# A change to a kernel

A Trainium2 kernel in Tile for eight cores. Each change is traced through the code before it is run; then its result is given, and at the end why.

## The inputs

From the reference program:

~~~python
kernel_name = 'mk_macaron_d1_jaxref_r8_1eaaf5'
_drawn_inputs = setup_float32
def setup_float32(seed: int=0):
    np.random.seed(seed)
    _w = jnp.asarray
    def _L0_attn_setup():
        import jax, jax.numpy as jnp
        import numpy as np
        key = jax.random.key(0)
        ks = jax.random.split(key, 5)
        Bsz, T, d = (8, 256, 128)
        x = jax.random.normal(ks[0], (Bsz, T, d), dtype=jnp.float32)
        W_in = jax.random.normal(ks[1], (d, d), dtype=jnp.float32) * (1.0 / np.sqrt(d))
        b_in = jnp.zeros((d,), dtype=jnp.float32)
        log_A = -jnp.ones((d,), dtype=jnp.float32)
        B_vec = jax.random.normal(ks[2], (d,), dtype=jnp.float32) * 0.05
        C = jax.random.normal(ks[3], (d, d), dtype=jnp.float32) * 0.05
        D = jnp.zeros((d,), dtype=jnp.float32)
        return {'x': x, 'W_in': W_in, 'b_in': b_in, 'log_A': log_A, 'B_vec': B_vec, 'C': C, 'D': D}
    _L0_attn_in = _L0_attn_setup()
    def _L0_ffn_setup():
        import jax, jax.numpy as jnp
        import numpy as np
        NUM_EXPERTS = 8
        EXPERT_CAPACITY = 2.0
        key = jax.random.key(0)
        k1, k2, k3, k4 = jax.random.split(key, 4)
        B, T, C, H, E = (4, 512, 128, 512, NUM_EXPERTS)
        x = jax.random.normal(k1, (B, T, C), jnp.float32)
        gate_w = jax.random.normal(k2, (C, E), jnp.float32) * 0.02
        w1 = jax.random.normal(k3, (E, C, H), jnp.float32) * 0.02
        w2 = jax.random.normal(k4, (E, H, C), jnp.float32) * 0.02
        return {'x': x, 'gate_w': gate_w, 'w1': w1, 'w2': w2}
    _L0_ffn_in = _L0_ffn_setup()
    _d = {'L0_attn_x': _L0_attn_in['x'], 'L0_attn_W_in': _L0_attn_in['W_in'], 'L0_attn_b_in': _L0_attn_in['b_in'], 'L0_attn_log_A': _L0_attn_in['log_A'], 'L0_attn_B_vec': _L0_attn_in['B_vec'], 'L0_attn_C': _L0_attn_in['C'], 'L0_attn_D': _L0_attn_in['D'], 'L0_ffn_gate_w': _L0_ffn_in['gate_w'], 'L0_ffn_w1': _L0_ffn_in['w1'], 'L0_ffn_w2': _L0_ffn_in['w2']}
    _x0 = _d['L0_attn_x']
    _d['L0_attn_x'] = jax.random.normal(jax.random.fold_in(jax.random.key(0), 1), (16, 256, 128), dtype=_x0.dtype)
    del _x0
    return _d
def setup_float32(seed=0):
    import zlib
    import numpy as np
    out = dict(_drawn_inputs(seed))
    spreads = {'L0_attn_b_in': (0.0, 2.0), 'L0_attn_log_A': (-1.0, 0.6), 'L0_attn_D': (0.0, 0.1)}
    factors = {'L0_ffn_gate_w': 5.288, 'L0_ffn_w1': 4.719, 'L0_ffn_w2': 4.641}
    for name, (base, spread) in spreads.items():
        noise = np.random.default_rng([zlib.crc32(name.encode()), seed]).standard_normal(out[name].shape)
        drawn = base * np.exp(spread * noise) if base else spread * noise
        out[name] = jnp.asarray(drawn.astype(out[name].dtype))
    for name, factor in factors.items():
        out[name] = (out[name] * factor).astype(out[name].dtype)
    return out
def setup_inputs():
    return {k: jnp.asarray(v).astype(jnp.bfloat16) for k, v in setup_float32(0).items()}
~~~

## The kernel

This version passes the check below.

~~~python
import numpy as np
import ml_dtypes
from concourse import bass, mybir
from concourse.masks import make_identity
from concourse.libnrt import ArmIdentity, get_dma_mask_from_physical
F32 = mybir.dt.float32
BF16 = mybir.dt.bfloat16
ALU = mybir.AluOpType
ACT = mybir.ActivationFunctionType
AX = mybir.AxisListType
P = 128
E = 8
K = 64
H = 512
EPS = 1e-5
BIG = 256.0
ND = 2
W = P + E
def input_shard_spec():
    return {"L0_attn_x": (("core_a", "core_b", "hbm"), None, None)}
def _constants(nc):
    bf = ml_dtypes.bfloat16
    ident = np.eye(P, dtype=np.float32)
    strict = np.triu(np.ones((P, P), np.float32), 1)
    slots = np.broadcast_to(np.repeat(np.arange(K, dtype=np.float32) - BIG, 2), (P, 2 * K))
    c2 = np.concatenate([strict, strict + ident, strict - BIG * ident, slots], 1).astype(bf)
    return nc.inline_tensor(c2, name="c2")
def kernel(tc, ins, outs):
    nc = tc.nc
    x_in = ins["L0_attn_x"]
    out = outs[0]
    c2_d = _constants(nc)
    arms = [ArmIdentity(k, n=512) for k in range(512)]
    at = {(k // 128, arm.logical): arm.pa for k, arm in enumerate(arms)}
    with (
        tc.tile_pool(name="const", bufs=1) as const,
        tc.tile_pool(name="work", bufs=2) as work,
        tc.tile_pool(name="small", bufs=2) as small,
        tc.tile_pool(name="hbuf", bufs=4) as hbuf,
        tc.tile_pool(name="hdense", bufs=ND) as hdense,
        tc.tile_pool(name="acc", bufs=1, space=bass.MemoryType.PSUM) as acc,
        tc.tile_pool(name="ps", bufs=6, space=bass.MemoryType.PSUM) as ps,
    ):
        def psum(shape, dt=F32):
            return ps.tile(shape, dt, name="t", tag="t")
        def warm(n, cols=256, after=None):
            w = psum([P, 512])
            for _ in range(n):
                mm = nc.tensor.matmul(w[:, 0:cols], lhsT=junk[:, 0:P], rhs=junk[:, 0:cols], start=True, stop=True)
                if after is not None:
                    tc.add_manual_dep(mm.ins, after.ins.name, mybir.DependencyInfo(
                        mybir.DependencyClass.Sync, mybir.DependencyReason.DATA), reason="pace")
        order = tc.manual_schedule(engines={
            mybir.EngineType.PE, mybir.EngineType.Activation, mybir.EngineType.DVE, mybir.EngineType.Pool})
        order.__enter__()
        xb = const.tile([P, 2, 2, P], BF16, name="xb")
        nc.sync.dma_start(out=xb[:], in_=x_in.rearrange("b (p j) c -> p b j c", j=2))
        gate_b = const.tile([P, E], BF16, name="gate_b")
        nc.scalar.dma_start(out=gate_b[:], in_=ins["L0_ffn_gate_w"][:, :])
        nc.scalar.preload_act_table_set("natural_log_exp_and_others")
        w1 = const.tile([P, E, H], BF16, name="w1")
        w2 = const.tile([P, E, 2, 2 * W], BF16, name="w2")
        w2t = const.tile([P, 1, E * H], BF16, name="w2t")
        def load_w1(lo, hi):
            nc.sync.dma_start(out=w1[:, lo:hi, :], in_=ins["L0_ffn_w1"][lo:hi].rearrange("e c h -> c e h"))
        def load_w2(lo, hi):
            nc.sync.dma_start(
                out=w2[:, lo:hi, :, E:2 * W - E].rearrange("p e q n -> p (e q) n"),
                in_=ins["L0_ffn_w2"][lo:hi].rearrange("e h c -> (e h) c").rearrange(
                    "(r p i) c -> p r (i c)", p=P, i=2))
        load_w1(0, ND)
        load_w2(0, ND)
        vec_b = const.tile([P, 3], BF16, name="vec_b")
        for i, n in enumerate(("L0_attn_log_A", "L0_attn_B_vec", "L0_attn_D")):
            nc.gpsimd.dma_start(out=vec_b[:, i:i + 1], in_=ins[n].rearrange("(p o) -> p o", o=1))
        cmat = const.tile([P, P], BF16, name="cmat")
        nc.gpsimd.dma_start(out=cmat[:], in_=ins["L0_attn_C"][:, :])
        nc.sync.dma_start_transpose(out=w2t[:], in_=ins["L0_ffn_w2"].rearrange("e h c -> (e h) c"))
        c2 = const.tile([P, 4 * P], BF16, name="c2")
        nc.sync.dma_start(out=c2[:], in_=c2_d[:, :])
        load_w1(ND, E)
        load_w2(ND, E)
        win = const.tile([P, P], BF16, name="win")
        nc.sync.dma_start(out=win[:], in_=ins["L0_attn_W_in"][:, :])
        brow = const.tile([1, P], BF16, name="brow")
        nc.sync.dma_start(out=brow[:], in_=ins["L0_attn_b_in"].rearrange("(o p) -> o p", o=1))
        junk = const.tile([P, 512], BF16, name="junk")
        nc.vector.memset(junk[:], 0.0)
        ident_f = const.tile([P, P], F32, name="ident_f")
        make_identity(nc, ident_f[:])
        ident_t = const.tile([P, P], BF16, name="ident_t")
        nc.vector.tensor_copy(ident_t[:], ident_f[:])
        ident_b = ident_t[:]
        center_t = const.tile([P, P], BF16, name="center_t")
        nc.vector.tensor_scalar(out=center_t[:], in0=ident_f[:], scalar1=1.0 / P, scalar2=None, op0=ALU.subtract)
        center_b = center_t[:]
        strict_b = c2[:, 0:P]
        incl_b = c2[:, P:2 * P]
        self_b = c2[:, 2 * P:3 * P]
        slots_b = c2[:, 3 * P:4 * P]
        ones_b = const.tile([P, 256], BF16, name="ones_b")
        nc.gpsimd.memset(ones_b[:], 1.0)
        eps = const.tile([P, 1], F32, name="eps")
        nc.gpsimd.memset(eps[:], EPS)
        every = const.tile([P, 7, 2, 256], BF16, name="every")
        xa = [acc.tile([P, 512], F32, name=f"xa{b}") for b in range(2)]
        xrow = [xa[b][:, 0:2 * (W + E)].rearrange("p (j n) -> p j n", j=2) for b in range(2)]
        xacc = [xrow[b][:, :, E:W] for b in range(2)]
        scores = [xrow[b][:, :, 0:E] for b in range(2)]
        chunks = [(j, b) for j in range(2) for b in range(2)]
        gate_f = const.tile([P, E], F32, name="gate_f")
        gate_hl = const.tile([P, 2, E], BF16, name="gate_hl")
        def slot(c):
            return 2 * (c % 2) + c // 2
        class Stats:
            def __init__(self):
                self.st = small.tile([P, 4, 6], F32, name="st")
                self.mv = small.tile([P, 4, 2], F32, name="mv")
                self.ln = small.tile([P, 4], F32, name="lnv")
                self.rstd = small.tile([P, 4], F32, name="rstd")
            def moments(self, chunk, cs):
                for c in cs:
                    nc.vector.bn_stats(out=self.st[:, slot(c), :], in_=chunk(*chunks[c]))
                for c in cs:
                    nc.vector.bn_aggr(out=self.mv[:, slot(c), :], in_=self.st[:, slot(c), :])
            def scale(self, cs):
                nc.scalar.activation(out=self.ln[:, cs], in_=self.mv[:, cs, 1], func=ACT.Ln, bias=eps[:, 0:1])
                nc.scalar.activation(out=self.rstd[:, cs], in_=self.ln[:, cs], func=ACT.Exp, scale=-0.5)
        def ffn(layer):
            stats = Stats()
            mx = small.tile([P, 4], F32, name="mx")
            mx_b = mx[:].rearrange("p (j b) -> p b j", j=2)
            z = small.tile([P, 4, E], F32, name="z")
            z_j = z[:].rearrange("p (j b) e -> p j b e", j=2)
            def top(b):
                nc.vector.tensor_reduce(out=mx_b[:, b], in_=scores[b], axis=AX.X, op=ALU.max)
            n, lo = (W + E, 0) if layer == 0 else (P, E)
            def w1_part(e, i):
                at_ = 256 * (i // 2) + i % 2
                return w1[:, e, at_:at_ + 255:2]
            def w2_part(e, i):
                if layer == 0:
                    at_ = W * (i % 2)
                    return slice(E * (i % 2), E * (i % 2) + W), w2[:, e, i // 2, at_:at_ + W]
                at_ = E + P * (i % 2)
                return slice(E, W), w2[:, e, i // 2, at_:at_ + P]
            if layer == 0:
                chunk = lambda j, b: xb[:, b, j, :]
                warm(8)
                g_ps = psum([P, E])
                xt_ps = [psum([P, 2, P], BF16), psum([P, 2, P], BF16)]
                for c, (j, b) in enumerate(chunks):
                    nc.tensor.transpose(xt_ps[j][:, b, :], chunk(j, b), ident_b)
                    if c == 1:
                        nc.tensor.matmul(g_ps[:], lhsT=center_b, rhs=gate_b[:], start=True, stop=True)
                for b in range(2):
                    for j in range(2):
                        nc.tensor.matmul(xacc[b][:, j, :], lhsT=ident_b, rhs=xb[:, b, j, :],
                                         start=j == 0, stop=True, skip_group_check=True)
                warm(1)
                xt = work.tile([P, 2, 2, P], BF16, name="xt0")
                nc.scalar.copy(gate_hl[:, 0, :], g_ps[:])
                nc.scalar.copy(gate_f[:], g_ps[:])
                nc.scalar.copy(xt[:, 0], xt_ps[0][:])
                nc.scalar.copy(xt[:, 1], xt_ps[1][:])
                stats.moments(chunk, range(4))
                nc.vector.tensor_tensor(out=gate_hl[:, 1, :], in0=gate_f[:], in1=gate_hl[:, 0, :], op=ALU.subtract)
                stats.scale(slice(0, 4))
                for c, (j, b) in enumerate(chunks):
                    for i in range(2):
                        nc.tensor.matmul(xrow[b][:, j, 0:E], lhsT=xt[:, j, b, :], rhs=gate_hl[:, i, :],
                                         start=False, stop=i == 1, skip_group_check=True)
                warm(8)
            else:
                chunk = lambda j, b: xacc[b][:, j, :]
                for b in range(2):
                    stats.moments(chunk, (b, 2 + b))
                    stats.scale(slice(2 * b, 2 * b + 2))
                    top(b)
            mv, rstd = stats.mv, stats.rstd
            xnb = work.tile([P, 4, P], BF16, name="xnb")
            if layer == 1:
                nmr = small.tile([P, 2], F32, name="nmr")
                nc.gpsimd.tensor_tensor(out=nmr[:], in0=mv[:, 0:2, 0], in1=rstd[:, 0:2], op=ALU.mult)
                nc.gpsimd.tensor_scalar(out=nmr[:], in0=nmr[:], scalar1=-1.0, scalar2=None, op0=ALU.mult)
            def normalize(c):
                nc.vector.tensor_scalar(
                    out=xnb[:, c, :], in0=chunk(*chunks[c]), scalar1=mv[:, slot(c), 0:1],
                    scalar2=rstd[:, slot(c):slot(c) + 1], op0=ALU.subtract, op1=ALU.mult)
            def normalize_act(c):
                nc.scalar.activation(out=xnb[:, c, :], in_=chunk(*chunks[c]), func=ACT.Identity,
                                     bias=nmr[:, slot(c):slot(c) + 1], scale=rstd[:, slot(c):slot(c) + 1])
            if layer == 0:
                for b in range(2):
                    top(b)
            for b in range(2):
                nc.vector.tensor_tensor(
                    out=z[:].rearrange("p (j b) e -> p b j e", j=2)[:, b], in0=scores[b],
                    in1=mx_b[:, b].unsqueeze(2).to_broadcast([P, 2, E]), op=ALU.subtract)
            nc.vector.tensor_tensor(
                out=z_j, in0=z_j,
                in1=rstd[:].rearrange("p (b j) -> p j b", b=2).unsqueeze(3).to_broadcast([P, 2, 2, E]), op=ALU.mult)
            normalize(layer)
            if layer == 1:
                normalize_act(0)
            nc.scalar.activation(out=z[:], in_=z[:], func=ACT.Exp)
            if layer == 1:
                normalize_act(2)
            else:
                nc.scalar.activation(out=a_pos[:], in_=vec_b[:, 0:1], func=ACT.Exp)
            nc.scalar.preload_act_table_set("gelu_and_others")
            sm = small.tile([P, 4], F32, name="sm")
            nc.vector.tensor_reduce(out=sm[:], in_=z[:], axis=AX.X, op=ALU.add)
            nc.vector.reciprocal(out=sm[:], in_=sm[:])
            p = small.tile([P, 4, E], F32, name="p")
            nc.vector.tensor_tensor(
                out=p[:], in0=z[:], in1=sm[:].unsqueeze(2).to_broadcast([P, 4, E]), op=ALU.mult)
            for c in (1, 2) if layer == 0 else (3,):
                normalize(c)
            pb = small.tile([P, 4, E], BF16, name="pb")
            nc.gpsimd.tensor_scalar(out=pb[:], in0=p[:], scalar1=0.5, scalar2=None, op0=ALU.mult)
            pt_ps = psum([32, P])
            nc.tensor.transpose(pt_ps[:], p[:].rearrange("p c e -> p (c e)"), ident_f[:])
            pt = small.tile([32, P], F32, name="pt")
            v = small.tile([32, K + 1], F32, name="v")
            nc.gpsimd.memset(v[:, 0:1], BIG)
            xt = work.tile([P, 4, P], BF16, name="xnt")
            first = (0, 1, 2, 3) if layer == 0 else (1, 0, 2, 3)
            hd = [hdense.tile([P, 4, 4, P], BF16, name="hd") for _ in range(ND)]
            yd = [hdense.tile([P, 4, n], BF16, name="yd") for _ in range(ND)]
            def dense1(d, parts=range(4), lo_=0, hi_=4):
                for i in parts:
                    h_ps = psum([P, 4, P])
                    nc.tensor.matmul(h_ps[:, lo_:hi_].rearrange("p c k -> p (c k)"), lhsT=w1_part(d, i),
                                     rhs=xt[:, lo_:hi_].rearrange("p c k -> p (c k)"), start=True, stop=True)
                    nc.scalar.activation(out=hd[d][:, i, lo_:hi_], in_=h_ps[:, lo_:hi_], func=ACT.Gelu)
            def dense2(d, half):
                y_ps = psum([P, 2, W + E])
                for c in range(2):
                    for i in range(4):
                        w, rhs = w2_part(d, i)
                        nc.tensor.matmul(y_ps[:, c, w], lhsT=hd[d][:, i, 2 * half + c, :], rhs=rhs,
                                         start=i == 0, stop=i >= 2, skip_group_check=True)
                return y_ps
            for r in range(8):
                src = pt if r else pt_ps
                nc.vector.max(out=v[:, 8 * r + 1:8 * r + 9], in_=src[:])
                if r == 0 and layer == 0:
                    normalize(3)
                if r < 7:
                    nc.vector.match_replace(
                        out=pt[:], in_to_replace=v[:, 8 * r + 1:8 * r + 9], in_values=src[:], imm_value=-1.0)
            turned = []
            for c in range(4):
                if c % 2 == 0:
                    turned.append(psum([P, 2, P], BF16))
                nc.tensor.transpose(turned[c // 2][:, c % 2, :], xnb[:, first[c], :], ident_b)
            nc.scalar.copy(xt[:, 0:2], turned[0][:])
            for half in range(2):
                dense1(0, range(0, 2), 2 * half, 2 * half + 2)
                if half == 0:
                    nc.scalar.copy(xt[:, 2:4], turned[1][:])
                dense1(0, range(2, 4), 2 * half, 2 * half + 2)
            dense1(1, (0, 1))
            if layer == 0:
                products = gate_products()
                next(products)
                next(products)
                state_constants()
            dense1(1, (2, 3))
            slots = iter([(0, 0), (0, 1), (1, 0), (1, 1)])
            first_kept, last_kept = [], []
            def dense_piece(kept):
                piece = next(slots, None)
                if piece:
                    kept.append((*piece, dense2(*piece)))
            def keep(engine_copy, kept):
                for d, half, y_ps in kept:
                    engine_copy(yd[d][:, 2 * half:2 * half + 2], y_ps[:, :, lo:lo + n])
            dense_piece(first_kept)
            dense_piece(first_kept)
            vb = small.tile([32, K + 1], F32, name="vb")
            nc.vector.stream_shuffle(vb[:], v[:], [(i + 16) % 32 for i in range(32)])
            vm = small.tile([16, K + 1], F32, name="vm")
            nc.vector.tensor_tensor_scan(
                out=vm[:], data0=v[0:16, :], data1=vb[0:16, ::-1], initial=-1.0, op0=ALU.max, op1=ALU.min)
            thr = vm[:, K:K + 1]
            tb_ps = psum([P, 16])
            nc.tensor.matmul(tb_ps[:], lhsT=thr.to_broadcast([16, P]), rhs=ident_f[0:16, 0:16],
                             start=True, stop=True)
            keep(nc.vector.tensor_copy, first_kept[0:1])
            dense_piece(last_kept)
            mk = small.tile([P, 2, 2, 16], BF16, name="mk")
            p_j = p[:].rearrange("p (j b) e -> p j (b e)", j=2)
            for i, op in enumerate((ALU.is_gt, ALU.is_equal)):
                nc.vector.tensor_tensor(
                    out=mk[:, :, i, :], in0=p_j, in1=tb_ps[:].unsqueeze(1).to_broadcast([P, 2, 16]), op=op)
            pos_ps = psum([P, 2, 2, 16])
            for j in range(2):
                nc.tensor.matmul(pos_ps[:, j], lhsT=incl_b if j else self_b, rhs=mk[:, 0],
                                 start=j == 0, stop=False, skip_group_check=True)
                for jj in range(2):
                    nc.tensor.matmul(pos_ps[:, j, 1, :], lhsT=ones_b[:, 0:P], rhs=mk[:, jj, 0, :],
                                     start=False, stop=False, skip_group_check=True)
                nc.tensor.matmul(pos_ps[:, j], lhsT=self_b if j else strict_b, rhs=mk[:, 1],
                                 start=False, stop=True, skip_group_check=True)
            keep(nc.vector.tensor_copy, first_kept[1:2])
            dense_piece(last_kept)
            pos = small.tile([P, 2, 2, E], BF16, name="pos")
            nc.vector.tensor_reduce(
                out=pos[:].rearrange("p j b e -> p j (b e)"), in_=pos_ps[:].rearrange("p j g r -> p j r g"),
                axis=AX.X, op=ALU.min)
            s = work.tile([P, 4, 4, K, 2], BF16, name="s")
            xin = work.tile([P, E, 2, K], BF16, name="xin")
            st_sb = work.tile([P, E, 2, P], BF16, name="st_sb")
            def onehot(q):
                nc.vector.tensor_tensor(
                    out=s[:, q],
                    in0=slots_b.rearrange("p (k e) -> p k e", e=2).unsqueeze(1).to_broadcast([P, 4, K, 2]),
                    in1=pos[:, :, :, 2 * q:2 * q + 2].rearrange("p j b e -> p (j b) e").unsqueeze(2)
                    .to_broadcast([P, 4, K, 2]),
                    op=ALU.is_equal)
            def gather(q):
                g_ps = psum([P, 2, K, 2])
                for b in range(2):
                    for j in range(2):
                        nc.tensor.matmul(g_ps[:, b], lhsT=xnb[:, 2 * j + b, :], rhs=s[:, q, 2 * j + b],
                                         start=j == 0, stop=j == 1)
                nc.scalar.copy(
                    xin[:, 2 * q:2 * q + 2], g_ps[:].rearrange("p b k e -> p e b k"))
            sw = {}
            def weigh(q):
                sw[q] = work.tile([P, 4, K, 2], BF16, name="sw")
                nc.vector.tensor_tensor(
                    out=sw[q][:], in0=s[:, q],
                    in1=pb[:, :, 2 * q:2 * q + 2].unsqueeze(2).to_broadcast([P, 4, K, 2]), op=ALU.mult)
            def transpose_s(q):
                st_ps = psum([P, 2, 2, P], BF16)
                for e in range(2):
                    for j in range(2):
                        nc.tensor.transpose(st_ps[:, e, j, :], sw[q][:, 2 * j:2 * j + 2, :, e], ident_b)
                nc.vector.tensor_copy(st_sb[:, 2 * q:2 * q + 2], st_ps[:])
            hb = {}
            def ffn1(e):
                h_ps = psum([P, 4, P])
                for i in range(4):
                    nc.tensor.matmul(
                        h_ps[:, i, :], lhsT=w1_part(e, i), rhs=xin[:, e].rearrange("p b k -> p (b k)"),
                        start=True, stop=True)
                hb[e] = hbuf.tile([P, 4, P], BF16, name="hb")
                nc.scalar.activation(out=hb[e][:], in_=h_ps[:], func=ACT.Gelu)
            yb = {}
            def ffn2(q):
                y_ps = psum([P, 2, W + E])
                for e in (0, 1):
                    for i in range(4):
                        w, rhs = w2_part(2 * q + e, i)
                        nc.tensor.matmul(y_ps[:, e, w], lhsT=hb[2 * q + e][:, i, :], rhs=rhs,
                                         start=i == 0, stop=i >= 2, skip_group_check=True)
                yb[q] = hbuf.tile([P, 2, n], BF16, name="yb")
                nc.vector.tensor_copy(yb[q][:], y_ps[:, :, lo:lo + n])
            def combine(q):
                for e in (0, 1):
                    for j in range(2):
                        for b in range(2):
                            r = slice(64 * b, 64 * b + 64)
                            nc.tensor.matmul(xrow[b][:, j, lo:lo + n], lhsT=st_sb[r, 2 * q + e, j, :],
                                             rhs=yb[q][r, e, :],
                                             start=False, stop=q == 3 and e == 1, skip_group_check=True)
            def weigh_dense():
                wd = small.tile([P, 4, ND], F32, name="wd")
                nc.gpsimd.tensor_scalar(
                    out=wd[:], in0=pos[:, :, :, 0:ND].rearrange("p j b e -> p (j b) e"), scalar1=K - BIG,
                    scalar2=None, op0=ALU.is_lt)
                nc.gpsimd.tensor_tensor(out=wd[:], in0=wd[:], in1=pb[:, :, 0:ND], op=ALU.mult)
                for c in range(4):
                    for d in range(ND):
                        nc.gpsimd.tensor_scalar(
                            out=dg[:, c, d, :], in0=ident_b, scalar1=wd[:, c, d:d + 1], scalar2=None, op0=ALU.mult)
            def combine_dense():
                for at_, c in enumerate(first):
                    j, b = chunks[c]
                    for d in range(ND):
                        nc.tensor.matmul(xrow[b][:, j, lo:lo + n], lhsT=dg[:, c, d, :], rhs=yd[d][:, at_, :],
                                         start=False, stop=False, skip_group_check=True)
            dg = work.tile([P, 4, ND, P], BF16, name="dg")
            weigh_dense()
            onehot(1)
            onehot(2)
            gather(1)
            onehot(3)
            gather(2)
            weigh(1)
            keep(nc.vector.tensor_copy, last_kept)
            gather(3)
            ffn1(2)
            ffn1(3)
            weigh(2)
            transpose_s(1)
            ffn1(4)
            ffn1(5)
            if layer == 0:
                next(products)
            transpose_s(2)
            weigh(3)
            ffn2(1)
            ffn1(6)
            ffn1(7)
            if layer == 0:
                next(products, None)
            transpose_s(3)
            ffn2(2)
            if layer == 0:
                nc.scalar.preload_act_table_set("natural_log_exp_and_others")
            combine_dense()
            ffn2(3)
            for q in range(1, 4):
                combine(q)
        def gate_products():
            wg_ps = psum([P, E, 4, E])
            for e in range(E):
                for i in range(4):
                    at_ = H * e + 256 * (i // 2) + i % 2
                    nc.tensor.matmul(wg_ps[:, e, i, :], lhsT=w2t[:, 0, at_:at_ + 255:2], rhs=gate_hl[:, 0, :],
                                     start=True, stop=True)
            yield
            for i in range(2):
                nc.scalar.copy(
                    w2[:, :, :, 0:E] if i == 0 else w2[:, :, :, 2 * W - E:2 * W],
                    wg_ps[:].rearrange("p e (q i) g -> p i e q g", i=2)[:, i])
            yield
            ct_ps = psum([P, P], BF16)
            nc.tensor.transpose(ct_ps[:], cmat[:], ident_b)
            ct = work.tile([P, P], BF16, name="ct")
            nc.scalar.copy(ct[:], ct_ps[:])
            yield
            cg_ps = psum([P, E])
            for i in range(2):
                nc.tensor.matmul(cg_ps[:], lhsT=ct[:], rhs=gate_hl[:, i, :], start=i == 0, stop=i == 1)
            nc.scalar.activation(out=cb_f[:, 0:E], in_=cg_ps[:], func=ACT.Copy, scale=vec[:, 1:2])
        a_pos = const.tile([P, 1], F32, name="a_pos")
        vec = const.tile([P, 3], F32, name="vec")
        cb_f = const.tile([P, W], F32, name="cb_f")
        a_bc = const.tile([P, 256], F32, name="a_bc")
        diag_d = const.tile([P, W], BF16, name="diag_d")
        cb_hl = const.tile([P, 2, W], BF16, name="cb_hl")
        def state_constants():
            nc.gpsimd.tensor_copy(vec[:], vec_b[:])
            nc.gpsimd.memset(a_bc[:], 0.0)
            nc.gpsimd.tensor_scalar(out=a_bc[:], in0=a_bc[:], scalar1=a_pos[:, 0:1], scalar2=None, op0=ALU.subtract)
            nc.gpsimd.tensor_scalar(
                out=diag_d[:, E:W], in0=ident_b, scalar1=vec[:, 2:3], scalar2=None, op0=ALU.mult)
            nc.gpsimd.tensor_scalar(
                out=diag_d[:, 0:E], in0=gate_f[:], scalar1=vec[:, 2:3], scalar2=None, op0=ALU.mult)
            nc.gpsimd.tensor_scalar(
                out=cb_f[:, E:W], in0=cmat[:], scalar1=vec[:, 1:2], scalar2=None, op0=ALU.mult)
        ffn(0)
        nc.gpsimd.tensor_copy(cb_hl[:, 0, :], cb_f[:])
        nc.gpsimd.tensor_tensor(out=cb_hl[:, 1, :], in0=cb_f[:], in1=cb_hl[:, 0, :], op=ALU.subtract)
        nc.gpsimd.memset(every[:], 0.0)
        warm(6, 512)
        stats = Stats()
        mv, rstd = stats.mv, stats.rstd
        xacc_chunk = lambda j, b: xacc[b][:, j, :]
        stats.moments(xacc_chunk, (0, 2))
        stats.scale(slice(0, 2))
        stats.moments(xacc_chunk, (1, 3))
        stats.scale(slice(2, 4))
        xn = work.tile([P, 2, 2, P], BF16, name="xn")
        for b in range(2):
            for j in range(2):
                c = 2 * j + b
                nc.vector.tensor_scalar(
                    out=xn[:, b, j, :], in0=xacc[b][:, j, :], scalar1=mv[:, slot(c), 0:1],
                    scalar2=rstd[:, slot(c):slot(c) + 1], op0=ALU.subtract, op1=ALU.mult)
        xt_ps = [psum([P, 2, P], BF16), psum([P, 2, P], BF16)]
        xt = work.tile([P, 2, 2, P], BF16, name="xtb")
        u_ps = [psum([P, 256]), psum([P, 256])]
        hs = work.tile([P, 2, P, 2], BF16, name="hs")
        for b in range(2):
            nc.tensor.matmul(u_ps[b][:], lhsT=brow[:], rhs=ones_b[0:1, :], start=True, stop=False)
        for b in range(2):
            for j in range(2):
                nc.tensor.transpose(xt_ps[b][:, j, :], xn[:, b, j, :], ident_b)
            nc.scalar.copy(xt[:, b], xt_ps[b][:])
        for b in range(2):
            nc.tensor.matmul(u_ps[b][:], lhsT=win[:], rhs=xt[:, b].rearrange("d j p -> d p j"),
                             start=False, stop=True)
            nc.vector.tensor_tensor_scan(
                out=hs[:, b].rearrange("s p j -> s (p j)"), data0=a_bc[:], data1=u_ps[b][:], initial=0.0,
                op0=ALU.mult, op1=ALU.add)
        gb = small.tile([P, 2, 2, E], F32, name="gb")
        for b in range(2):
            nc.scalar.copy(gb[:, b], xrow[b][:, :, W:W + E])
        for b in range(2):
            for j in range(2):
                nc.tensor.matmul(xrow[b][:, j, 0:W], lhsT=xt[:, b, j, :], rhs=diag_d[:],
                                 start=False, stop=False, skip_group_check=True)
        for b in range(2):
            nc.tensor.matmul(xrow[b][:, :, 0:E], lhsT=ident_f[:], rhs=gb[:, b],
                             start=False, stop=False, skip_group_check=True)
            for j in range(2):
                for i in range(2):
                    nc.tensor.matmul(xrow[b][:, j, 0:W], lhsT=hs[:, b, :, j], rhs=cb_hl[:, i, :],
                                     start=False, stop=i == 1, skip_group_check=True)
        warm(22)
        ffn(1)
        mine = const.tile([P, 2, 2, P], BF16, name="mine")
        nc.vector.tensor_copy(mine[:, 0], xacc[0])
        nc.scalar.copy(mine[:, 1], xacc[1])
        order.__exit__(None, None, None)
        with tc.collective(replica_groups=[list(range(8))], shared_outs=[every[:]], sems=3) as cc:
            for arm in tc.SwitchCoreId([mybir.EngineType.Pool]):
                node, rank = int(arm) // 128, arm.logical % 8
                root = at[node, arm.logical - rank]
                if rank:
                    for b in range(2):
                        cc.remote_dma(
                            every[:, rank - 1, b, :], mine[:, b].rearrange("p j c -> p (j c)"),
                            remote_sem=cc.sems[1 + b if rank >= 4 else 0], pid=root.pnc, routing_id=root.rid,
                            dma_engine_mask=get_dma_mask_from_physical(arm.pa.phys, root.phys))
                else:
                    cc.wait_entry_barrier(synchronizes=[])
                    inc = [get_dma_mask_from_physical(at[node, arm.logical + r].phys, arm.pa.phys).bit_count()
                           for r in range(8)]
                    cc.wait_inc(cc.sems[0], 2 * sum(inc[1:4]), acquire=[every[:, 0:3]])
                    for b in range(2):
                        cc.wait_inc(cc.sems[1 + b], sum(inc[4:8]), acquire=[every[:, 3:7, b, :]])
        o = out.rearrange("(r b) (p j) c -> p r b (j c)", j=2, b=2)
        nc.scalar.dma_start(out=o[:, 0], in_=mine[:].rearrange("p b j c -> p b (j c)"))
        nc.sync.dma_start(out=o[:, 1:4], in_=every[:, 0:3])
        nc.scalar.dma_start(out=o[:, 4:8, 0], in_=every[:, 3:7, 0, :])
        nc.sync.dma_start(out=o[:, 4:8, 1], in_=every[:, 3:7, 1, :])
~~~

## The check

Each version is built for the chip and then run in the instruction-level simulator with its race detector on. The run must end, and the outputs must be finite and agree with the reference within bounds. A version can fail by a data race, a semaphore race, a deadlock, NaN or inf, wrong values, a read of memory that it has not written, or a refusal by the build. The simulator fills memory that was never written with NaN and refuses most reads of bytes that still belong to an earlier tile. Tile gives a tile its slot at its first write; tiles of one tag take their slots in the order in which the code first writes them, while other ready work may be reordered; a deadlock over slots is found when the kernel is built.

## Change 1, to the kernel above

~~~diff
--- before.py
+++ after.py
@@ -22,7 +22,7 @@
     bf = ml_dtypes.bfloat16
     ident = np.eye(P, dtype=np.float32)
     strict = np.triu(np.ones((P, P), np.float32), 1)
-    slots = np.broadcast_to(np.repeat(np.arange(K, dtype=np.float32) - BIG, 2), (P, 2 * K))
+    slots = np.broadcast_to(np.arange(K, dtype=np.float32) - BIG, (P, K))
     c2 = np.concatenate([strict, strict + ident, strict - BIG * ident, slots], 1).astype(bf)
     return nc.inline_tensor(c2, name="c2")
 def kernel(tc, ins, outs):
@@ -36,7 +36,7 @@
         tc.tile_pool(name="const", bufs=1) as const,
         tc.tile_pool(name="work", bufs=2) as work,
         tc.tile_pool(name="small", bufs=2) as small,
-        tc.tile_pool(name="hbuf", bufs=4) as hbuf,
+        tc.tile_pool(name="hbuf", bufs=6) as hbuf,
         tc.tile_pool(name="hdense", bufs=ND) as hdense,
         tc.tile_pool(name="acc", bufs=1, space=bass.MemoryType.PSUM) as acc,
         tc.tile_pool(name="ps", bufs=6, space=bass.MemoryType.PSUM) as ps,
@@ -70,13 +70,8 @@
                     "(r p i) c -> p r (i c)", p=P, i=2))
         load_w1(0, ND)
         load_w2(0, ND)
-        vec_b = const.tile([P, 3], BF16, name="vec_b")
-        for i, n in enumerate(("L0_attn_log_A", "L0_attn_B_vec", "L0_attn_D")):
-            nc.gpsimd.dma_start(out=vec_b[:, i:i + 1], in_=ins[n].rearrange("(p o) -> p o", o=1))
-        cmat = const.tile([P, P], BF16, name="cmat")
-        nc.gpsimd.dma_start(out=cmat[:], in_=ins["L0_attn_C"][:, :])
         nc.sync.dma_start_transpose(out=w2t[:], in_=ins["L0_ffn_w2"].rearrange("e h c -> (e h) c"))
-        c2 = const.tile([P, 4 * P], BF16, name="c2")
+        c2 = const.tile([P, 3 * P + K], BF16, name="c2")
         nc.sync.dma_start(out=c2[:], in_=c2_d[:, :])
         load_w1(ND, E)
         load_w2(ND, E)
@@ -97,11 +92,16 @@
         strict_b = c2[:, 0:P]
         incl_b = c2[:, P:2 * P]
         self_b = c2[:, 2 * P:3 * P]
-        slots_b = c2[:, 3 * P:4 * P]
+        slots_b = c2[:, 3 * P:3 * P + K]
         ones_b = const.tile([P, 256], BF16, name="ones_b")
         nc.gpsimd.memset(ones_b[:], 1.0)
         eps = const.tile([P, 1], F32, name="eps")
         nc.gpsimd.memset(eps[:], EPS)
+        vec_b = const.tile([P, 3], BF16, name="vec_b")
+        for i, n in enumerate(("L0_attn_log_A", "L0_attn_B_vec", "L0_attn_D")):
+            nc.gpsimd.dma_start(out=vec_b[:, i:i + 1], in_=ins[n].rearrange("(p o) -> p o", o=1))
+        cmat = const.tile([P, P], BF16, name="cmat")
+        nc.gpsimd.dma_start(out=cmat[:], in_=ins["L0_attn_C"][:, :])
         every = const.tile([P, 7, 2, 256], BF16, name="every")
         xa = [acc.tile([P, 512], F32, name=f"xa{b}") for b in range(2)]
         xrow = [xa[b][:, 0:2 * (W + E)].rearrange("p (j n) -> p j n", j=2) for b in range(2)]
@@ -118,15 +118,16 @@
                 self.mv = small.tile([P, 4, 2], F32, name="mv")
                 self.ln = small.tile([P, 4], F32, name="lnv")
                 self.rstd = small.tile([P, 4], F32, name="rstd")
-            def moments(self, chunk, cs):
+            def moments(self, chunk, cs, between=lambda: None):
                 for c in cs:
                     nc.vector.bn_stats(out=self.st[:, slot(c), :], in_=chunk(*chunks[c]))
+                between()
                 for c in cs:
                     nc.vector.bn_aggr(out=self.mv[:, slot(c), :], in_=self.st[:, slot(c), :])
             def scale(self, cs):
                 nc.scalar.activation(out=self.ln[:, cs], in_=self.mv[:, cs, 1], func=ACT.Ln, bias=eps[:, 0:1])
                 nc.scalar.activation(out=self.rstd[:, cs], in_=self.ln[:, cs], func=ACT.Exp, scale=-0.5)
-        def ffn(layer):
+        def ffn(layer, done):
             stats = Stats()
             mx = small.tile([P, 4], F32, name="mx")
             mx_b = mx[:].rearrange("p (j b) -> p b j", j=2)
@@ -160,11 +161,11 @@
                 warm(1)
                 xt = work.tile([P, 2, 2, P], BF16, name="xt0")
                 nc.scalar.copy(gate_hl[:, 0, :], g_ps[:])
-                nc.scalar.copy(gate_f[:], g_ps[:])
                 nc.scalar.copy(xt[:, 0], xt_ps[0][:])
                 nc.scalar.copy(xt[:, 1], xt_ps[1][:])
-                stats.moments(chunk, range(4))
-                nc.vector.tensor_tensor(out=gate_hl[:, 1, :], in0=gate_f[:], in1=gate_hl[:, 0, :], op=ALU.subtract)
+                nc.scalar.copy(gate_f[:], g_ps[:])
+                stats.moments(chunk, range(4), lambda: nc.vector.tensor_tensor(
+                    out=gate_hl[:, 1, :], in0=g_ps[:], in1=gate_hl[:, 0, :], op=ALU.subtract))
                 stats.scale(slice(0, 4))
                 for c, (j, b) in enumerate(chunks):
                     for i in range(2):
@@ -217,8 +218,9 @@
                 out=p[:], in0=z[:], in1=sm[:].unsqueeze(2).to_broadcast([P, 4, E]), op=ALU.mult)
             for c in (1, 2) if layer == 0 else (3,):
                 normalize(c)
-            pb = small.tile([P, 4, E], BF16, name="pb")
-            nc.gpsimd.tensor_scalar(out=pb[:], in0=p[:], scalar1=0.5, scalar2=None, op0=ALU.mult)
+            pb = small.tile([P, 4, E, 2], BF16, name="pb")
+            nc.gpsimd.tensor_scalar(out=pb[:], in0=p[:].unsqueeze(3).to_broadcast([P, 4, E, 2]), scalar1=0.5,
+                                    scalar2=None, op0=ALU.mult)
             pt_ps = psum([32, P])
             nc.tensor.transpose(pt_ps[:], p[:].rearrange("p c e -> p (c e)"), ident_f[:])
             pt = small.tile([32, P], F32, name="pt")
@@ -306,40 +308,42 @@
                                  start=False, stop=True, skip_group_check=True)
             keep(nc.vector.tensor_copy, first_kept[1:2])
             dense_piece(last_kept)
-            pos = small.tile([P, 2, 2, E], BF16, name="pos")
+            pos = small.tile([P, 4, E, 2], BF16, name="pos")
             nc.vector.tensor_reduce(
-                out=pos[:].rearrange("p j b e -> p j (b e)"), in_=pos_ps[:].rearrange("p j g r -> p j r g"),
+                out=pos[:].rearrange("p (j b) e d -> p j (b e) d", j=2),
+                in_=pos_ps[:].rearrange("p j g r -> p j r g").unsqueeze(3).to_broadcast([P, 2, 16, 2, 2]),
                 axis=AX.X, op=ALU.min)
-            s = work.tile([P, 4, 4, K, 2], BF16, name="s")
+            s = work.tile([P, 4, 4, 2, K], BF16, name="s")
             xin = work.tile([P, E, 2, K], BF16, name="xin")
-            st_sb = work.tile([P, E, 2, P], BF16, name="st_sb")
+            st_sb = work.tile([P, 4, 4, P], BF16, name="st_sb")
+            def paired(v):
+                return v.rearrange("p c e (k d) -> p c e k d", d=2)
             def onehot(q):
                 nc.vector.tensor_tensor(
-                    out=s[:, q],
-                    in0=slots_b.rearrange("p (k e) -> p k e", e=2).unsqueeze(1).to_broadcast([P, 4, K, 2]),
-                    in1=pos[:, :, :, 2 * q:2 * q + 2].rearrange("p j b e -> p (j b) e").unsqueeze(2)
-                    .to_broadcast([P, 4, K, 2]),
+                    out=paired(s[:, q]),
+                    in0=slots_b.rearrange("p (k d) -> p k d", d=2).unsqueeze(1).unsqueeze(1)
+                    .to_broadcast([P, 4, 2, K // 2, 2]),
+                    in1=pos[:, :, 2 * q:2 * q + 2].unsqueeze(3).to_broadcast([P, 4, 2, K // 2, 2]),
                     op=ALU.is_equal)
             def gather(q):
-                g_ps = psum([P, 2, K, 2])
+                g_ps = psum([P, 2, 2, K])
                 for b in range(2):
                     for j in range(2):
                         nc.tensor.matmul(g_ps[:, b], lhsT=xnb[:, 2 * j + b, :], rhs=s[:, q, 2 * j + b],
                                          start=j == 0, stop=j == 1)
                 nc.scalar.copy(
-                    xin[:, 2 * q:2 * q + 2], g_ps[:].rearrange("p b k e -> p e b k"))
+                    xin[:, 2 * q:2 * q + 2], g_ps[:].rearrange("p b e k -> p e b k"))
             sw = {}
             def weigh(q):
-                sw[q] = work.tile([P, 4, K, 2], BF16, name="sw")
+                sw[q] = work.tile([P, 4, 2, K], BF16, name="sw")
                 nc.vector.tensor_tensor(
-                    out=sw[q][:], in0=s[:, q],
-                    in1=pb[:, :, 2 * q:2 * q + 2].unsqueeze(2).to_broadcast([P, 4, K, 2]), op=ALU.mult)
+                    out=paired(sw[q][:]), in0=paired(s[:, q]),
+                    in1=pb[:, :, 2 * q:2 * q + 2].unsqueeze(3).to_broadcast([P, 4, 2, K // 2, 2]), op=ALU.mult)
             def transpose_s(q):
-                st_ps = psum([P, 2, 2, P], BF16)
-                for e in range(2):
-                    for j in range(2):
-                        nc.tensor.transpose(st_ps[:, e, j, :], sw[q][:, 2 * j:2 * j + 2, :, e], ident_b)
-                nc.vector.tensor_copy(st_sb[:, 2 * q:2 * q + 2], st_ps[:])
+                st_ps = psum([P, 4, P], BF16)
+                for c in range(4):
+                    nc.tensor.transpose(st_ps[:, c, :], sw[q][:, c].rearrange("p e k -> p (e k)"), ident_b)
+                nc.vector.tensor_copy(st_sb[:, q], st_ps[:])
             hb = {}
             def ffn1(e):
                 h_ps = psum([P, 4, P])
@@ -350,37 +354,33 @@
                 hb[e] = hbuf.tile([P, 4, P], BF16, name="hb")
                 nc.scalar.activation(out=hb[e][:], in_=h_ps[:], func=ACT.Gelu)
             yb = {}
-            def ffn2(q):
-                y_ps = psum([P, 2, W + E])
-                for e in (0, 1):
-                    for i in range(4):
+            def ffn2(q, b, copy):
+                y_ps = psum([P, W + E])
+                for i in range(4):
+                    for e in (0, 1):
                         w, rhs = w2_part(2 * q + e, i)
-                        nc.tensor.matmul(y_ps[:, e, w], lhsT=hb[2 * q + e][:, i, :], rhs=rhs,
-                                         start=i == 0, stop=i >= 2, skip_group_check=True)
-                yb[q] = hbuf.tile([P, 2, n], BF16, name="yb")
-                nc.vector.tensor_copy(yb[q][:], y_ps[:, :, lo:lo + n])
-            def combine(q):
-                for e in (0, 1):
-                    for j in range(2):
-                        for b in range(2):
-                            r = slice(64 * b, 64 * b + 64)
-                            nc.tensor.matmul(xrow[b][:, j, lo:lo + n], lhsT=st_sb[r, 2 * q + e, j, :],
-                                             rhs=yb[q][r, e, :],
-                                             start=False, stop=q == 3 and e == 1, skip_group_check=True)
+                        nc.tensor.matmul(y_ps[K * e:K * e + K, w], lhsT=hb[2 * q + e][:, i, K * b:K * b + K],
+                                         rhs=rhs, start=i == 0, stop=i >= 2, skip_group_check=True)
+                yb[q, b] = hbuf.tile([P, n], BF16, name="yb")
+                copy(yb[q, b][:], y_ps[:, lo:lo + n])
+            def combine(q, b):
+                for j in range(2):
+                    nc.tensor.matmul(xrow[b][:, j, lo:lo + n], lhsT=st_sb[:, q, 2 * j + b, :], rhs=yb[q, b][:],
+                                     start=False, stop=q == 3, skip_group_check=True)
             def weigh_dense():
                 wd = small.tile([P, 4, ND], F32, name="wd")
                 nc.gpsimd.tensor_scalar(
-                    out=wd[:], in0=pos[:, :, :, 0:ND].rearrange("p j b e -> p (j b) e"), scalar1=K - BIG,
+                    out=wd[:], in0=pos[:, :, 0:ND, 0], scalar1=K - BIG,
                     scalar2=None, op0=ALU.is_lt)
-                nc.gpsimd.tensor_tensor(out=wd[:], in0=wd[:], in1=pb[:, :, 0:ND], op=ALU.mult)
-                for c in range(4):
+                nc.gpsimd.tensor_tensor(out=wd[:], in0=wd[:], in1=pb[:, :, 0:ND, 0], op=ALU.mult)
+                for c in (0, 2, 1, 3):
                     for d in range(ND):
                         nc.gpsimd.tensor_scalar(
                             out=dg[:, c, d, :], in0=ident_b, scalar1=wd[:, c, d:d + 1], scalar2=None, op0=ALU.mult)
-            def combine_dense():
+            def combine_dense(b):
                 for at_, c in enumerate(first):
-                    j, b = chunks[c]
-                    for d in range(ND):
+                    j, b_ = chunks[c]
+                    for d in range(ND) if b_ == b else ():
                         nc.tensor.matmul(xrow[b][:, j, lo:lo + n], lhsT=dg[:, c, d, :], rhs=yd[d][:, at_, :],
                                          start=False, stop=False, skip_group_check=True)
             dg = work.tile([P, 4, ND, P], BF16, name="dg")
@@ -403,19 +403,25 @@
                 next(products)
             transpose_s(2)
             weigh(3)
-            ffn2(1)
             ffn1(6)
             ffn1(7)
             if layer == 0:
                 next(products, None)
+                nc.scalar.preload_act_table_set("natural_log_exp_and_others")
             transpose_s(3)
-            ffn2(2)
-            if layer == 0:
-                nc.scalar.preload_act_table_set("natural_log_exp_and_others")
-            combine_dense()
-            ffn2(3)
             for q in range(1, 4):
-                combine(q)
+                ffn2(q, 0, nc.vector.tensor_copy)
+            ffn2(1, 1, nc.vector.tensor_copy)
+            combine_dense(0)
+            for q in range(1, 4):
+                combine(q, 0)
+            done(0)
+            for q in range(2, 4):
+                ffn2(q, 1, nc.scalar.copy)
+            combine_dense(1)
+            for q in range(1, 4):
+                combine(q, 1)
+            done(1)
         def gate_products():
             wg_ps = psum([P, E, 4, E])
             for e in range(E):
@@ -454,25 +460,26 @@
                 out=diag_d[:, 0:E], in0=gate_f[:], scalar1=vec[:, 2:3], scalar2=None, op0=ALU.mult)
             nc.gpsimd.tensor_scalar(
                 out=cb_f[:, E:W], in0=cmat[:], scalar1=vec[:, 1:2], scalar2=None, op0=ALU.mult)
-        ffn(0)
+        stats = Stats()
+        xn = work.tile([P, 2, 2, P], BF16, name="xn")
+        def normalize(b, j):
+            i = 2 * b + j
+            nc.vector.tensor_scalar(
+                out=xn[:, b, j, :], in0=xacc[b][:, j, :], scalar1=stats.mv[:, i, 0:1],
+                scalar2=stats.rstd[:, i:i + 1], op0=ALU.subtract, op1=ALU.mult)
+        def state_front(b):
+            stats.moments(lambda j, b: xacc[b][:, j, :], (b, 2 + b))
+            stats.scale(slice(2 * b, 2 * b + 2))
+            if b == 0:
+                normalize(0, 0)
+            else:
+                for at_ in ((0, 1), (1, 0), (1, 1)):
+                    normalize(*at_)
+        ffn(0, state_front)
         nc.gpsimd.tensor_copy(cb_hl[:, 0, :], cb_f[:])
         nc.gpsimd.tensor_tensor(out=cb_hl[:, 1, :], in0=cb_f[:], in1=cb_hl[:, 0, :], op=ALU.subtract)
         nc.gpsimd.memset(every[:], 0.0)
-        warm(6, 512)
-        stats = Stats()
-        mv, rstd = stats.mv, stats.rstd
-        xacc_chunk = lambda j, b: xacc[b][:, j, :]
-        stats.moments(xacc_chunk, (0, 2))
-        stats.scale(slice(0, 2))
-        stats.moments(xacc_chunk, (1, 3))
-        stats.scale(slice(2, 4))
-        xn = work.tile([P, 2, 2, P], BF16, name="xn")
-        for b in range(2):
-            for j in range(2):
-                c = 2 * j + b
-                nc.vector.tensor_scalar(
-                    out=xn[:, b, j, :], in0=xacc[b][:, j, :], scalar1=mv[:, slot(c), 0:1],
-                    scalar2=rstd[:, slot(c):slot(c) + 1], op0=ALU.subtract, op1=ALU.mult)
+        warm(3, 512)
         xt_ps = [psum([P, 2, P], BF16), psum([P, 2, P], BF16)]
         xt = work.tile([P, 2, 2, P], BF16, name="xtb")
         u_ps = [psum([P, 256]), psum([P, 256])]
@@ -483,7 +490,6 @@
             for j in range(2):
                 nc.tensor.transpose(xt_ps[b][:, j, :], xn[:, b, j, :], ident_b)
             nc.scalar.copy(xt[:, b], xt_ps[b][:])
-        for b in range(2):
             nc.tensor.matmul(u_ps[b][:], lhsT=win[:], rhs=xt[:, b].rearrange("d j p -> d p j"),
                              start=False, stop=True)
             nc.vector.tensor_tensor_scan(
@@ -504,10 +510,10 @@
                     nc.tensor.matmul(xrow[b][:, j, 0:W], lhsT=hs[:, b, :, j], rhs=cb_hl[:, i, :],
                                      start=False, stop=i == 1, skip_group_check=True)
         warm(22)
-        ffn(1)
         mine = const.tile([P, 2, 2, P], BF16, name="mine")
-        nc.vector.tensor_copy(mine[:, 0], xacc[0])
-        nc.scalar.copy(mine[:, 1], xacc[1])
+        def finish(b):
+            (nc.scalar.copy if b else nc.vector.tensor_copy)(mine[:, b], xacc[b])
+        ffn(1, finish)
         order.__exit__(None, None, None)
         with tc.collective(replica_groups=[list(range(8))], shared_outs=[every[:]], sems=3) as cc:
             for arm in tc.SwitchCoreId([mybir.EngineType.Pool]):
@@ -517,17 +523,17 @@
                     for b in range(2):
                         cc.remote_dma(
                             every[:, rank - 1, b, :], mine[:, b].rearrange("p j c -> p (j c)"),
-                            remote_sem=cc.sems[1 + b if rank >= 4 else 0], pid=root.pnc, routing_id=root.rid,
+                            remote_sem=cc.sems[2 if b and rank >= 4 else b], pid=root.pnc, routing_id=root.rid,
                             dma_engine_mask=get_dma_mask_from_physical(arm.pa.phys, root.phys))
                 else:
                     cc.wait_entry_barrier(synchronizes=[])
                     inc = [get_dma_mask_from_physical(at[node, arm.logical + r].phys, arm.pa.phys).bit_count()
                            for r in range(8)]
-                    cc.wait_inc(cc.sems[0], 2 * sum(inc[1:4]), acquire=[every[:, 0:3]])
-                    for b in range(2):
-                        cc.wait_inc(cc.sems[1 + b], sum(inc[4:8]), acquire=[every[:, 3:7, b, :]])
+                    cc.wait_inc(cc.sems[0], sum(inc[1:8]), acquire=[every[:, :, 0, :]])
+                    cc.wait_inc(cc.sems[1], sum(inc[1:4]), acquire=[every[:, 0:3, 1, :]])
+                    cc.wait_inc(cc.sems[2], sum(inc[4:8]), acquire=[every[:, 3:7, 1, :]])
         o = out.rearrange("(r b) (p j) c -> p r b (j c)", j=2, b=2)
+        nc.sync.dma_start(out=o[:, 1:8, 0], in_=every[:, :, 0, :])
         nc.scalar.dma_start(out=o[:, 0], in_=mine[:].rearrange("p b j c -> p b (j c)"))
-        nc.sync.dma_start(out=o[:, 1:4], in_=every[:, 0:3])
-        nc.scalar.dma_start(out=o[:, 4:8, 0], in_=every[:, 3:7, 0, :])
+        nc.scalar.dma_start(out=o[:, 1:4, 1], in_=every[:, 0:3, 1, :])
         nc.sync.dma_start(out=o[:, 4:8, 1], in_=every[:, 3:7, 1, :])
~~~

### Trace

1. Hunks in diff order.
 - `slots` shrinks to [P, K] and `c2` to 3P+K columns; `slots_b` follows.
 - `hbuf` goes from 4 to 6 slots (tags `hb`, `yb`).
 - The `vec_b` and `cmat` loads move later on the Pool queue.
 - `moments` gains `between`, and `ffn` gains `done`.
 - `gate_hl[:, 1]` is computed from `g_ps` in PSUM, and the `gate_f` copy moves down.
 - `pb` becomes [P,4,E,2] and `pos` becomes [P,4,E,2].
 - `s` and `sw` become expert-major; `paired` views feed `onehot` and `weigh`.
 - `st_sb` becomes [P,4,4,P], with one transpose per chunk.
 - `ffn2` and `combine` are split by b, and `combine_dense` by b.
 - The tail of `ffn` is reordered. `state_front` and `finish` run from inside `ffn`.
 - `warm(6,512)` becomes `warm(3,512)`, and two b loops are merged.
 - The remote semaphores, waits and output DMAs are regrouped.

2. Constants. The concatenation is 128+128+128+64 = 448 columns, and `c2` has 3*128+64 = 448. The slot values run from -256 to -193 and are exact in bf16. `vec_b` is first read by the `a_pos` activation and by `state_constants`, and `cmat` in `state_constants`; all are traced after the loads. This closes.

3. Gate. Is `g_ps` still alive at the DVE subtract? The live PSUM tiles there are `g_ps`, two `xt_ps` and the `warm` tile, 4 of 6. ACT also reads that bank for `gate_f`, and Tile serializes two engines on one bank. The subtract has one PSUM input and one SBUF input, and its bf16 output goes to SBUF. `gate_hl[:, 0]` is written by ACT first. `gate_f` is still written before Pool reads it for `diag_d`.

4. `pb` and `pos`. The Pool op writes a contiguous 4*8*2 and reads `p` as [1,32],[0,2]. The `tensor_reduce` reads `pos_ps` [P,2,2,16] as j (step 32, 2), r (step 1, 16), d (step 0, 2), g (step 16, 2), which is four element dims. The Trainium skill describes the operand encoding as a 4-D tensor layout with partitions in a separate channel count, so four free dims can be encoded where an instruction carries that layout. The output `(j b) e d` is contiguous and its values are duplicated over d.

5. `onehot(q)`. Do the operands fit a VectorE `tensor_tensor`?
 - Output `paired(s[:, q])`: c step 128, e step 64, k step 2, d step 1. This is fully contiguous and merges to [1,512].
 - `in0`: c and e have step 0, then k step 2 and d step 1. Its k and d merge to [1,64].
 - `in1` is `pos[:, :, 2 * q:2 * q + 2].unsqueeze(3).to_broadcast([P, 4, 2, K // 2, 2])`: c step 16 count 4, e step 2 count 2, k step 0 count 32, d step 1 count 2.
 - Can c and e merge? That needs step 16 = 2*2, and it fails. Can e and k merge? That needs step 2 = 0*32, and it fails. Can k and d merge? That needs step 0 = 2, and it fails.
 
 `in1` therefore needs four element dims. The old `in1` was (j b) step 8 count 4, k step 0 count 64, e step 1 count 2: exactly three.

6. What layout does this instruction have? The Trainium skill (DVE scalar operands) names the layout `s3s3d3_tt` and calls it three 3-D patterns, with no immediates. The big-picture page gives 64-byte instructions. A 4-byte start plus three 2-byte steps and three 2-byte counts is 16 bytes, or 48 for three operands. Three 4-D operands would take 60 bytes, leaving four for header, semaphores, dtypes and op. Partitions are counted separately, so 3-D means three element dims, and the four of `in1` do not fit. The first instance is `onehot(1)` in layer 0: pos offset 4, dims [16,4],[2,2],[0,32],[1,2].

7. `weigh(q)` repeats the shape: `pb[:, :, 2q:2q+2]` has steps 16, 2, 0, 1 and counts 4, 2, 32, 2. The other `tensor_tensor` calls stay within three: `z_j` with `rstd` broadcast has [2,2,E], and the masks have [2,16]. Nothing printed shows the builder splitting a wide operand into several instructions, so whether it does is unseen.

8. Would the values be right otherwise? `sw[q][:, c]` flattened is e*64+k, so the transpose puts expert e at partitions 64e..64e+63. `hb` columns are b*64+k. `ffn2(q,b)` takes `K*b:K*b+K` and writes rows `K*e:K*e+K`, which matches the `st_sb` rows. `combine` contracts both experts at once over 128 rows. The chunk index 2j+b agrees with the (j b) order of `pos` and `pb`.

9. Written bits in `ffn2`. For i=0, e=0, start clears quadrants 0-1 of the bank; for e=1 it clears quadrants 2-3. In layer 0, i=0 writes columns 0..135. Then i=1 writes 8..143, accumulating on 8..135 and overwriting 136..143, where the bits are clear. The copy reads 0..143, all written. In layer 1 it reads 8..135. The output start at partition 64 is a legal column tile, and column tiles may share a bank.

10. Slots. `hb[2]` to `hb[7]` are six live tiles with bufs 6. Six `yb` tiles per layer fit six slots, and layer 1 reuses them after layer 0's combines. For `sw`, `weigh(3)` is traced after `transpose_s(1)`, so two slots suffice. In the tail each `y_ps` is copied at once, so its slot waits on nothing traced later. The added SBUF is a couple of KiB against a total far below the limit.

11. `state_front`. The outer `Stats` is created before `ffn(0)` but first written in its tail; each tag then has two live tiles at most. For b=0, chunks 0 and 2 go to slots 0 and 1; for b=1, chunks 1 and 3 go to 2 and 3. `normalize` uses 2b+j, which matches. `done(0)` follows the last `combine(q, 0)`, and of the two accumulators the later matmuls of this `ffn` write only xa1. The ln/exp table is preloaded after the last Gelu, and copies belong to every set. `a_pos`, `vec` and `cb_f` are assigned before the call.

12. `finish` copies `xacc[b]` after its last combine, and `mine` is created before `ffn(1)`. In the merged loop both `u_ps` tiles and both `xt_ps` tiles make four live.

13. Collective. Ranks 1-7 send b=0 on sem 0, and the wait is `sum(inc[1:8])`. Ranks 1-3 send b=1 on sem 1, wait `sum(inc[1:4])`; ranks 4-7 send b=1 on sem 2, wait `sum(inc[4:8])`. Each wait needs every increment of its semaphore. The acquires cover all of `every`, and the DMAs cover o[1:8,0], o[0], o[1:4,1] and o[4:8,1].

14. Weighing. Data flow, slots, PSUM bits and semaphores all close. The open fault is the fourth element dim of `in1` in `onehot` and `weigh`, against a three-dim `tensor_tensor` layout. It does not depend on schedule and would be met at build time. The doubt is whether the builder rewrites such an operand. The forecast is a refusal by the build.

Verdict before the run: the build refuses it (chance of passing: 42 in 100).

### Result

The version passed the check.

## Why change 1 passed

A near version was refused by the build:

~~~text
AssertionError: matmul: the stationary operand (lhsT) lowers to [[512, 128], [1, 2], [2, 64]], which must be a [K, M] pattern with exactly one free dimension (got 3 dims including the partition dim); slice or rearrange lhsT so its free dims merge (the compiler back end: "RHS AP can only have one free dimension")
~~~

From that version to this one (the hunks that bear on the fault; 6 others are left out):

~~~diff
--- before.py
+++ after.py
@@ -329,15 +333,15 @@
                                          start=j == 0, stop=j == 1)
                 nc.scalar.copy(
-                    xin[:, 2 * q:2 * q + 2], g_ps[:].rearrange("p b k e -> p e b k"))
+                    xin[:, 2 * q:2 * q + 2], g_ps[:].rearrange("p b e k -> p e b k"))
             sw = {}
             def weigh(q):
-                sw[q] = work.tile([P, 4, K, 2], BF16, name="sw")
+                sw[q] = work.tile([P, 4, 2, K], BF16, name="sw")
                 nc.vector.tensor_tensor(
-                    out=sw[q][:], in0=s[:, q],
-                    in1=pb[:, :, 2 * q:2 * q + 2].unsqueeze(2).to_broadcast([P, 4, K, 2]), op=ALU.mult)
+                    out=paired(sw[q][:]), in0=paired(s[:, q]),
+                    in1=pb[:, :, 2 * q:2 * q + 2].unsqueeze(3).to_broadcast([P, 4, 2, K // 2, 2]), op=ALU.mult)
             def transpose_s(q):
                 st_ps = psum([P, 4, P], BF16)
                 for c in range(4):
-                    nc.tensor.transpose(st_ps[:, c, :], sw[q][:, c].rearrange("p k e -> p e k"), ident_b)
+                    nc.tensor.transpose(st_ps[:, c, :], sw[q][:, c].rearrange("p e k -> p (e k)"), ident_b)
                 nc.vector.tensor_copy(st_sb[:, q], st_ps[:])
             hb = {}
~~~

The likeliest break was the stationary operand of the new per-chunk transpose. It must hold both experts' 64 slots as one free dimension, e-major, so that `st_sb[:, q, 2 * j + b, :]` has expert e on rows 64e to 64e+63. Those are the rows that `ffn2` fills through `y_ps[K * e:K * e + K, w]`.

The near version kept `sw` as [P, 4, K, 2] and passed `sw[q][:, c].rearrange("p k e -> p e k")`. That view has free dims [1, 2] and [2, 64], which cannot merge, and the message prints exactly them: `[[512, 128], [1, 2], [2, 64]]`. The rule comes from the message: lhsT must be a [K, M] pattern with exactly one free dimension.

This version allocates `sw[q] = work.tile([P, 4, 2, K], BF16, name="sw")` and passes `sw[q][:, c].rearrange("p e k -> p (e k)")`. The dims are then [64, 2] and [1, 64], and they merge to [1, 128].

The price is an `in1` with four free dims in `onehot` and `weigh`: [16, 4], [2, 2], [0, 32], [1, 2] for `pos`. The pass shows that the build and simulator take it. How it is encoded is not printed.

On a chip. No chip run of this version is shown, and a pass in the simulator leaves that open.

The trace in hindsight. Step 6 went wrong. It says "3-D means three element dims, and the four of `in1` do not fit". It took the name `s3s3d3_tt` for the only layout of a `tensor_tensor` and reinforced it with a byte count whose field sizes and header size were partly assumed.

The passing kernel already showed a wide operand on this call. Its z multiply by `rstd` uses `to_broadcast([P, 2, 2, E])`, with steps 1, 2, 0 on `in1`: three dims. So it did not prove four, but nothing printed refused four, and the SBUF page describes operands as a 4-D tensor layout. Step 14 turned this doubt into the forecast.

Step 8 found the row order right but never asked whether the lhsT of the transpose merges to one free dimension. That was the real risk, and `rearrange("p e k -> p (e k)")` closes it.

Step 10's "a total far below the limit" rested on no total that it added up, though the growth is small.

To carry over. When a change re-lays a tile that feeds a matmul or transpose, write out the stationary operand's [step, count] pairs and check that the free dims merge into one. Do not forecast a refusal of a VectorE `tensor_tensor` for four free dims from the name of one instruction layout.
